# A change to a kernel

A Trainium2 kernel in raw Bass. Each change is traced through the code before it is run; then its result is given, and at the end why.

## The inputs

From the reference program:

~~~python
kernel_name = 'mk_flamingo_gated_d1_seqx_r2_9f6bb4'
~~~

The reference program's inputs, by name, type and shape:

~~~text
x: float32 [2, 2048, 512]
ctx_1024: float32 [2, 154, 512]
g_xattn: float32 [1]
g_ffn: float32 [1]
L0_xattn_wq: float32 [512, 1024]
L0_xattn_wk: float32 [512, 1024]
L0_xattn_wv: float32 [512, 1024]
L0_xattn_wo: float32 [1024, 512]
L0_xattn_bo: float32 [512]
L0_xattn_w1: float32 [512, 2048]
L0_xattn_b1: float32 [2048]
L0_xattn_w2: float32 [2048, 512]
L0_xattn_b2: float32 [512]
L0_xattn_ln1_g: float32 [512]
L0_xattn_ln1_b: float32 [512]
L0_xattn_ln2_g: float32 [512]
L0_xattn_ln2_b: float32 [512]
L0_ffn_Wg: float32 [8, 512]
L0_ffn_W1: float32 [8, 512, 2048]
L0_ffn_b1: float32 [8, 2048]
L0_ffn_W2: float32 [8, 2048, 512]
L0_ffn_b2: float32 [8, 512]
~~~

## The kernel

This version passes the check below. Parts that the changes do not touch are left out, as marked.

~~~python
from contextlib import ExitStack
import concourse.bass as bass
from concourse import mybir
F32 = mybir.dt.float32
F16 = mybir.dt.float16
I32 = mybir.dt.int32
U32 = mybir.dt.uint32
ALU = mybir.AluOpType
ACT = mybir.ActivationFunctionType
AX = mybir.AxisListType.X
P = 128
RSQRT_MAGIC = 1597463007.0
EPS = 1e-5
L2_FLOOR = 1e-24
WS = 256.0
XS = 64.0
HS = 32.0
QK_BACK = 1.0 / (WS * XS)
Y_BACK = 1.0 / (WS * HS)
RAW_RING = 4
DENSE_RING = 3
MW_RING = 4
class Chain:
    def __init__(self, eng, sem):
        self.eng, self.sem, self.n = eng, sem, 0
    def __call__(self, ins):
        self.n += 1
        ins.then_inc(self.sem, 1)
    def wait(self):
        if self.n:
            self.eng.wait_ge(self.sem, self.n)
    def reset(self):
        self.wait()
        if self.n:
            self.eng.sem_clear(self.sem)
# ... lines 36 to 49 stand in the diff
    return [(e[0], 0, int(e[1])) for e in order.split()]
def prologue_schedule():
    front = first_front()
    def upto(name, j):
        n = front.index((name, 0, j)) + 1
        out = front[:n]
        del front[:n]
        return out
    out = [("P", i) for i in range(4)] + [("t", i) for i in range(3)] + [("P", i) for i in range(4, 8)]
    out += [("c", 0), ("K", 0)] + [("P", i) for i in range(8, 12)]
    out += [("K", 1), ("V", 0), ("X", 0), ("V", 1), ("K", 2), ("V", 2)] + upto("C", 0)
    out += [("m", 0), ("m", 1), ("m", 2), ("m", 3)] + upto("A", 1)
    out += [("W", n) for n in range(4)] + upto("C", 1) + [("W", n) for n in range(4, 8)] + upto("A", 2)
    out += [("W", 8), ("W", 9)] + upto("C", 2) + [("W", 10)] + upto("A", 3) + [("W", 11), ("W", 12)]
    out += upto("C", 3) + [("W", 13)] + upto("G", 1) + [("W", 14), ("W", 15)]
    out += upto("E", 3) + [("X", 1)] + upto("G", 2) + [("w", i) for i in range(3)] + upto("F", 3)
# ... lines 66 to 96 stand in the diff
def phase_events(g):
# ... lines 98 to 114 stand in the diff
            for off, name in ((0, "a"), (2, "B"), (2, "C"), (4, "d"), (7 + j % 2, "F"), (11, "g")):
                put(b + off, (name, g + 1, j))
                if g in (5, 6) and name == "F":
                    put(b + off, ("kc", 0, 4 * (g - 5) + j))
                    put((12, 17, 23, 28)[j], ("k", 0, 4 * (g - 5) + j))
            if j == 0 and g:
                put(1, ("Q", g + 1, 0))
            if j < 3:
                put(START[j + 1] - 3, ("N", g + 1, j + 1))
                put(START[j + 1] - 3 + (j > 0), ("Q", g + 1, j + 1))
    if g + 2 < DENSE:
        for j in range(4):
# ... lines 127 to 142 stand in the diff
        for j in range(4):
            put(j, ("Y", 7, j))
        put(4, ("y", 7))
        for j in range(4):
            put(5 + j // 2, ("Z", 7, j))
        put(8, ("H", 7, 0))
# ... lines 149 to 192 stand in the diff
CONV, CONV_AT, CONV_USE = conversions()
def build(nc, t):
    x_d, ctx_d = t["x"], t["ctx_1024"]
    B, S, D = x_d.shape
    CTX = ctx_d.shape[1]
    INNER = t["L0_xattn_wq"].shape[1]
    MLP = t["L0_xattn_w1"].shape[1]
    E = t["L0_ffn_Wg"].shape[0]
    K = D // P
    CT = INNER // P
    FT = MLP // P
    HD = 64
    NT = B * S // P
    TB = S // P
    CHUNKS = NT // 4
    HALF = CHUNKS // 2
    TOPK = 256
    REST = CTX - P
    assert (D, INNER, MLP, E, B, CHUNKS, 4 * FT * 2) == (512, 1024, 2048, 8, 2, DENSE, 128)
# ... lines 212 to 218 stand in the diff
    PLAN = [phase_events(g) for g in range(PHASES)]
    def walk():
        for g in range(PHASES):
            for p in range(SLOTS):
                yield from PLAN[g][p]
    AUX_ORDER = [e for e in PRO if e[0] in AUX] + [e for e in walk() if e[0] in AUX]
    U = {e: n for n, e in enumerate(AUX_ORDER)}
    A = {e: n for n, e in enumerate(e for e in AUX_ORDER if e[0] in AUX_ACT)}
    TURN = {e[1:]: n for n, e in enumerate(e for e in walk() if e[0] == "T")}
    PRO_FRONT = {("F", 0, j) for j in range(4)} | {("G", 0, j) for j in range(4)}
    LISTS = [e for e in walk() if e[0] == "M"]
    LIST_AT = {e[1:]: n for n, e in enumerate(LISTS)}
    for c in range(CHUNKS):
        for j in range(4):
            assert U["C", c, j] == U["B", c, j] + 1
    def batches(g):
        return (0, 1) if g < DENSE else ITEMS[g - DENSE][1]
    def tokens(g):
        return 4 * P if len(batches(g)) == 2 else 2 * P
    def x_half(g):
# ... lines 239 to 245 stand in the diff
    evacs, held = 0, {}
    for g in range(PHASES):
        bank_free[g] = {q: held.get(q) for q in y_banks(g)}
        for q in y_banks(g):
            evacs += 1
            EVAC[g, q] = held[q] = evacs
    SCATTERED, turns = {}, [0] * 4
    for i in range(len(ITEMS)):
        SCATTERED[i] = list(turns)
        for q in turn_tiles(i):
# ... lines 256 to 262 stand in the diff
            r = CONV[CONV_USE[g, m]][2]
            if r is not None:
                RING_END[r] = g * FT + 2 * s + 2
    with ExitStack() as ctx:
        def sb(name, shape, dt=F32):
            return ctx.enter_context(nc.sbuf_tensor("sb_" + name, shape, dt))
        def sem(name):
            return ctx.enter_context(nc.semaphore(name))
        WQP = sb("wq_wp0", [P, 4 * 4096], F16)
        WP1 = sb("wp1", [P, 2 * 4096], F16)
        W1 = sb("w1", [P, 2 * 8192], F16)
        W2 = sb("w2", [P, 2 * 8192], F16)
        def cols(ap, at, n, k):
            return ap[:, at:at + n].rearrange("p (k n) -> p k n", k=k)
        wq = [cols(WQP, i * 4096, 4096, K) for i in range(2)]
        wp = [[cols(WQP, 8192 + i * 4096, 4096, CT) for i in range(2)],
              [cols(WP1, i * 4096, 4096, CT) for i in range(2)]]
        w1 = [cols(W1, i * 8192, 8192, K) for i in range(2)]
        w2 = [cols(W2, i * 8192, 8192, FT) for i in range(2)]
        wk = [cols(W2, i * 4096, 4096, K) for i in range(2)]
# ... lines 283 to 312 left out
        def z_slot(c, j):
            return z_at[j if c == CHUNKS - 1 else j % 2]
        def zT_slot(c, j):
            return zT_at[j % 2 if c == CHUNKS - 1 else 0]
        ctx_t = [z[:, 0, :], z[:, 1, :], zT[:, :, :].rearrange("p k n -> p (k n)")]
        draw = ctx_t
        ident = sb("ident", [P, P])
# ... lines 320 to 339 left out
        tile_id = sb("tile_id", [P, NT // B])
        logit = sb("logit", [P, NT, E])
        prob = sb("prob", [P, NT, E])
        smx = sb("smx", [P, 2, TB])
# ... lines 344 to 349 left out
        lists = sb("lists", [P, 2, 2])
# ... lines 351 to 356 left out
        rep = [wp1f[:, 0:2048], rows[:, 2:6, :].rearrange("p i n -> p (i n)")]
# ... lines 358 to 366 left out
        onehot = QREG[:, :].bitcast(F16).rearrange("p (i n) -> p i n", i=TB)
# ... lines 368 to 370 left out
        def prob_of(b):
            return prob[:, b * TB:(b + 1) * TB, :]
# ... lines 373 to 375 left out
        py = ctx.enter_context(nc.psum_tensor("py", [P, 4, 512], F32))
        ph = ctx.enter_context(nc.psum_tensor("ph", [P, 2, 512], F32))
        pa = ctx.enter_context(nc.psum_tensor("pa", [P, 2, 512], F32))
        def bank_for(e):
            if e in PRO_FRONT:
                return ph[:, "GF".index(e[0]), :]
            return pa[:, U[e] % 2, :]
# ... lines 383 to 412 left out
        xn_ready = sem("xn_ready")
        acc_ready = sem("acc_ready")
        pe_aux = sem("pe_aux")
        act_aux = sem("act_aux")
        aux_done = sem("aux_done")
        sq_used = sem("sq_used")
        x_hi, x_lo, s_xT = sem("x_high"), sem("x_split"), sem("x_turned")
        q_hi, q_lo, s_qT = sem("q_high"), sem("q_split"), sem("q_turned")
        n_hi, n_lo, s_nT = sem("xn_high"), sem("xn_split"), sem("xn_turned")
        t_hi, t_lo, s_tT = sem("token_high"), sem("token_split"), sem("token_turned")
        s_wst = sem("wp1_stored")
        s_wld = sem("wp1_loaded")
        h_ready = sem("h_ready")
        gelu_done = sem("gelu_done")
        h_high = sem("h_high")
        h_split = sem("h_split")
        s2_done = sem("s2_done")
        y_evac = sem("y_evac")
        z_ready = sem("z_ready")
        s_out = [[sem(f"xa_stored{i}{j}") for j in range(4)] for i in range(2)]
        s_zst = [sem(f"z_stored{j}") for j in range(2)]
        dve = sem("dve_chain")
# ... lines 435 to 442 stand in the diff
        tk_oh = sem("topk_onehot")
        tk_ids = sem("topk_ids")
        s_mw = [[sem(f"mw{w}_loaded{i}") for i in range(2)] for w in (1, 2)]
        mw_hi = sem("mw_hi")
        mw_lo = sem("mw_lo")
        s_mb2 = [sem(f"mb2_loaded{i}") for i in range(2)]
        s_g = [sem(f"gathered{q}") for q in range(4)]
        s_sc = [sem(f"scattered{q}") for q in range(4)]
        GATHERED, seen = {}, [0] * 4
        for i in range(len(ITEMS)):
            for q in turn_tiles(i):
                seen[q] += 1
                GATHERED[i, q] = 16 * seen[q]
        def rows_of(w, k):
            return w[k * P:(k + 1) * P, :]
        pieces = []
        for w_d, w_s in ((t["L0_xattn_wk"], wk), (t["L0_xattn_wv"], wv), (t["L0_xattn_wq"], wq)):
            for k in range(K):
                pieces.append((rows_of(w_d, k), [w_s[i][:, k, :] for i in range(2)]))
        KV_PIECES, Q_PIECES = 2 * K, 3 * K
# ... lines 463 to 507 left out
        def _(sp):
# ... lines 509 to 522 left out
            def load_group(n):
                e, m, _ = CONV[n]
                if n == 0:
                    sp.wait_ge(tk_cnt, STEPS)
                elif n == 1:
                    for s in (s_xT, s_qT, s_nT):
                        sp.wait_ge(s, 16 * 4 * (CHUNKS - 1))
# ... lines 530 to 535 left out
            for b in range(B):
                sp.dma_start(ctx_t[b], ctx_d[b, 0:P, :]).then_inc(s_ctx, 16)
            sp.wait_ge(s_ctxz, 1)
            for b in range(B):
# ... lines 540 to 575 left out
            def store_z(c, j):
                sp.wait_ge(z_ready, 4 * c + j + 1)
                at = row0(c % HALF, j)
                sp.dma_start(z_rows[c // HALF][at:at + P, :], z_slot(c, j)).then_inc(s_zst[j % 2], 16)
            def load_b2(i):
                if i >= 2:
                    sp.wait_ge(y_evac, EVAC[DENSE + i - 2, y_banks(DENSE + i - 2)[-1]])
                else:
                    sp.wait_ge(xh_ready, 4 * CHUNKS)
                e = ITEMS[i][0]
                sp.dma_start(mb2[i % 2], t["L0_ffn_b2"][e:e + 1, :].broadcast_to([P, D])).then_inc(s_mb2[i % 2], 16)
            def turn_x(c, j):
                n, before = 4 * (c - 1) + j, 4 * c + j - 1
                sp.wait_ge(x_lo, n + 1)
                sp.wait_ge(pe_aux, U["C", before // 4, before % 4] + 1)
                sp.dma_start_transpose(out=xT[:, :, :, :].rearrange("p h k n -> p (h k) n"), in_=x_parts).then_inc(s_xT, 16)
            def turn_q(c, j):
                n, before = 4 * (c - 1) + j, 4 * c + j - 1
                sp.wait_ge(q_lo, n + 1)
                sp.wait_ge(pe_aux, U["F", before // 4, before % 4] + 1)
                sp.dma_start_transpose(out=qT[:, :, :, :].rearrange("p h c n -> p (h c) n"), in_=q_parts).then_inc(s_qT, 16)
            def both_parts(buf):
                return ARENA[:, buf * 4096 + 2048:buf * 4096 + 4096].bitcast(F16).rearrange("p (k n) -> p k n", k=2 * K)
            def turn_xn(c, j):
                sp.wait_ge(n_lo, 4 * (c - 1) + j + 1)
                if c >= 2:
                    sp.wait_ge(h_ready, FT * (c - 1))
                sp.dma_start_transpose(out=both_parts(c % 2)[:, :, j * P:(j + 1) * P], in_=n_parts).then_inc(s_nT, 16)
            def turn_tokens(i, q):
                buf, at = x_half(DENSE + i)
                at += P * turn_tiles(i).index(q)
                sp.wait_ge(t_lo, TURN[i, q] + 1)
# ... lines 608 to 621 stand in the diff
                if 1 <= g <= DENSE:
                    store_xa(g - 1)
                if g >= DENSE:
                    load_b2(g - DENSE)
                for p in range(SLOTS):
                    if g == 0 and p % 2 == 1:
                        for i in ((6, 7, 8) if p == 1 else (p + 6, p + 7)):
                            if i < len(dense):
                                load_dense(i)
                    for name, *i in PLAN[g][p]:
                        if name == "Z":
                            store_z(*i)
                        if name == "a":
                            turn_x(*i)
                        if name == "d":
                            turn_q(*i)
                        if name == "g":
# ... lines 639 to 646 stand in the diff
                            load_group(i[0] + 2)
                if g == HALF - 2:
                    sp.wait_ge(s_wst, 16)
                    sp.wait_ge(pe_aux, U["F", HALF - 1, 3] + 1)
                    sp.dma_start(WQP[:, 8192:16384], wp_rows).then_inc(s_wld, 16)
                if g == DENSE - 2:
                    load_group(0)
                    load_group(1)
            for q in range(4):
                sp.wait_ge(s_sc[q], 16 * SCATTERED[len(ITEMS)][q])
        @block.gpsimd
        def _(pool):
            ch = Chain(pool, s_poolc)
            pool.memset(ctx_t[2], 0.0).then_inc(s_ctxz, 1)
            ch(pool.memset(ident[:, :], 0.0))
            ch(pool.memset(ones16[:, :], 1.0))
            ch(pool.iota(tile_id[:, :], pattern=[[P, TB]], base=0, channel_multiplier=1,
                         allow_small_or_imprecise_dtypes=True))
            ch(pool.memset(below16[:, :], 1.0))
            pool.iota(iota16[:, :], pattern=[[1, TOPK]], base=0, channel_multiplier=0,
                      allow_small_or_imprecise_dtypes=True).then_inc(s_pool0, 1)
            ch.wait()
            pool.affine_select(out=ident[:, :], in_=ident[:, :], compare_op=ALU.not_equal, fill=1.0,
# ... lines 670 to 676 left out
            for i in (2, 3):
                pool.memset(vctx[i], 0.0).then_inc(s_pool0, 1)
            pool.wait_ge(s_crow, 1)
            for i in range(3):
                pool.wait_ge(ctx_norm, i + 1)
                ch(pool.tensor_tensor(ctx_t[i], ctx_t[i], g1r, ALU.mult))
                ch.wait()
                pool.tensor_tensor(ctx_t[i], ctx_t[i], b1r, ALU.add).then_inc(ctx_aff, 1)
            def norm_affine(c, j):
                pool.wait_ge(normed, 4 * c + j + 1)
                ch(pool.tensor_tensor(xh, xh, g1r, ALU.mult))
                ch.wait()
                pool.tensor_tensor(xh, xh, b1r, ALU.add).then_inc(xh_ready, 1)
            def add_bo(c, j):
                pool.wait_ge(q_made, 4 * c + j + 1)
                pool.tensor_tensor(qb[:, j % 2, :], qb[:, j % 2, :], bor, ALU.add).then_inc(qb_ready, 1)
            def x1_affine(c, j):
                a = acc[c % 2][:, j, :]
                pool.wait_ge(x_used, 4 * c + j + 1)
                pool.tensor_tensor(a, a, tb2r, ALU.add).then_inc(acc_ready, 1)
                pool.wait_ge(xn_norm, 4 * c + j + 1)
                ch(pool.tensor_tensor(xn[:, :], xn[:, :], g2r, ALU.mult))
                ch.wait()
                pool.tensor_tensor(xn[:, :], xn[:, :], b2r, ALU.add).then_inc(xn_ready, 1)
            def gather(i):
                e, of = ITEMS[i]
                pool.wait_ge(tk_ids, max(LIST_AT[e, b] for b in of) + 1)
                for s in range(2):
                    pool.wait_ge(s_zst[s], 32 * (HALF if of == (0,) else CHUNKS))
                for n, q in enumerate(turn_tiles(i)):
                    if i < 2:
                        pool.wait_ge(x_used, 4 * CHUNKS)
                    else:
                        before = max(k for k in range(i) if q in turn_tiles(k))
                        pool.wait_ge(t_lo, TURN[before, q] + 1)
                    at = 2 * of[0] + n
                    pool.indirect_dma_start(
                        out=zg[:, q, :], out_offset=None, in_=z_rows[at // 2][:, :],
                        in_offset=bass.IndirectOffsetOnAxis(ap=ids[:, e, at:at + 1], axis=0),
                        bounds_check=S - 1, oob_is_err=False).then_inc(s_g[q], 16)
            def scatter(i):
                e, of = ITEMS[i]
                if i == 0:
                    for j in range(4):
                        for k in range(2):
                            pool.wait_ge(s_out[k][j], 16 * HALF)
                for q in range(4):
                    if SCATTERED[i][q]:
                        pool.wait_ge(s_sc[q], 16 * SCATTERED[i][q])
                for n, (q, y) in enumerate(zip(turn_tiles(i), out_tiles(i))):
                    at = 2 * of[0] + n
                    pool.wait_ge(y_evac, EVAC[DENSE + i, y_banks(DENSE + i)[n]])
                    ch(pool.tensor_tensor(y, y, gs[:, e, at:at + 1].broadcast_to([P, D]), ALU.mult))
                    ch.wait()
                    pool.indirect_dma_start(
                        out=out_rows[:, :], out_offset=bass.IndirectOffsetOnAxis(ap=rows_out[:, e, at:at + 1], axis=0),
                        in_=y, in_offset=None, bounds_check=B * S - 1, oob_is_err=True,
                        compute_op=ALU.add).then_inc(s_sc[q], 16)
            def event(name, *i):
                if name == "N":
                    norm_affine(*i)
                elif name == "Q":
                    add_bo(*i)
                elif name == "F":
                    x1_affine(*i)
                elif name == "gather":
                    gather(*i)
            pool.wait_ge(s_crow, 2)
            norm_affine(0, 0)
            add_bo(0, 0)
            pool.wait_ge(pe_kv, KV["V", 2, 1] + 1)
            pool.memset(mT[:, :, :, :].rearrange("p b c n -> p (b c n)"), 0.0).then_inc(s_mz, 1)
            for e in first_front():
                event(*e)
            norm_affine(1, 0)
            add_bo(1, 0)
            for g in range(PHASES):
                for p in range(SLOTS):
                    for e in PLAN[g][p]:
                        event(*e)
                if g >= DENSE:
                    scatter(g - DENSE)
                ch.reset()
        @block.scalar
        def _(act):
            def piece_hi(i):
                act.wait_ge(s_raw[i % RAW_RING], 16 * (i // RAW_RING + 1))
                dst = pieces[i][1][0]
                act.activation(dst, raw_view(i), ACT.Copy, scale=WS).then_inc(raw_hi, 1)
            def dense_hi(i):
# ... lines 767 to 784 left out
            def aux_hi(e, dst, scale=1.0):
                src = bank_for(e)
                act.wait_ge(pe_aux, U[e] + 1)
# ... lines 788 to 790 left out
            def square(e, n):
                act.wait_ge(pe_aux, U[e] + 1)
                if n:
                    act.wait_ge(sq_used, n)
                act.activation(sq[:, :], bank_for(e), ACT.Square).then_inc(act_aux, 1)
            def event(e):
# ... lines 797 to 799 left out
                elif name in ("B", "C"):
# ... lines 801 to 806 left out
                elif name == "a":
                    n = 4 * i[0] + i[1] - 4
                    act.wait_ge(xh_ready, n + 5)
                    act.wait_ge(s_xT if n else s_wst, 16 * max(n, 1))
                    act.activation(x_parts[:, 0:D], xh, ACT.Copy).then_inc(x_hi, 1)
                elif name == "d":
                    n = 4 * i[0] + i[1] - 4
                    act.wait_ge(aux_done, U["C", *i] + 1)
                    act.wait_ge(s_qT if n else s_wst, 16 * max(n, 1))
                    act.activation(q_parts[:, 0:INNER], QREG[:, 0:INNER], ACT.Copy).then_inc(q_hi, 1)
                elif name == "g":
                    n = 4 * i[0] + i[1] - 4
                    act.wait_ge(xn_ready, n + 5)
                    act.wait_ge(s_nT if n else s_wst, 16 * max(n, 1))
                    act.activation(n_parts[:, 0:D], xn[:, :], ACT.Copy).then_inc(n_hi, 1)
                elif name == "T":
# ... lines 823 to 826 left out
                    else:
                        act.wait_ge(s_xT, 16 * 4 * (CHUNKS - 1))
                    if n == 4:
                        act.wait_ge(pe_aux, U["L", CHUNKS - 1, 3] + 1)
                    act.activation(t_parts[:, 0:D], zg[:, i[1], :], ACT.Copy, scale=XS).then_inc(t_hi, 1)
                elif name == "ex":
                    act.wait_ge(tk_sub, i[0] + 1)
                    act.activation(prob_of(i[0]), prob_of(i[0]), ACT.Exp).then_inc(tk_exp, 1)
                elif name == "v":
                    group_hi(i[0])
            def gelu(g, s):
# ... lines 838 to 844 left out
                else:
                    bias = b1m_of(ITEMS[g - DENSE][0], f_of(g, s))
# ... lines 847 to 852 left out
            def group_hi(n):
                e, m, r = CONV[n]
                if r is None:
                    act.wait_ge(h_ready, (CHUNKS - 1) * FT + 2 * m + 2)
                elif r >= MW_RING:
                    act.wait_ge(s2_done, RING_END[r - MW_RING])
                elif r >= 2:
                    act.wait_ge(pe_aux, U["F", CHUNKS - 1, 3] + 1)
                act.wait_ge(s_mw[0][n % 2], 16 * (n // 2 + 1))
                act.activation(conv_up(n)[0], raw_up(n), ACT.Copy, scale=WS).then_inc(mw_hi, 1)
                if r is None:
                    act.wait_ge(s2_done, (CHUNKS - 1) * FT + 2 * m + 2)
# ... lines 865 to 879 left out
            for g in range(PHASES):
# ... lines 881 to 890 left out
                if g + 1 < PHASES:
                    gelu(g + 1, 0)
        @block.vector
        def _(v):
# ... lines 895 to 918 left out
            def aux_lo(e, hi, lo, scale=None):
                src = bank_for(e)
                v.wait_ge(act_aux, A[e] + 1)
                if scale is None:
                    TT(lo, bank(src, lo), hi, ALU.subtract).then_inc(aux_done, 1)
                else:
                    STT(lo, bank(src, lo), scale, hi, ALU.mult, ALU.subtract).then_inc(aux_done, 1)
# ... lines 926 to 929 left out
            def normalise_heads(sums, n_sq, src, dst, scale, free):
# ... lines 931 to 933 left out
                for h in range(2):
                    TT(dst[h].rearrange("p (h d) -> p h d", d=HD),
                       src[h].rearrange("p (h d) -> p h d", d=HD),
                       nwt[:, 1, 8 * h:8 * h + 8].unsqueeze(2).broadcast_to([P, 8, HD]),
# ... lines 938 to 969 left out
            def add_attention(e):
                _, c, j = e
                x1, a = qb[:, j % 2, :], acc[c % 2][:, j, :]
                v.wait_ge(pe_aux, U[e] + 1)
                v.wait_ge(qb_ready, 4 * c + j + 1)
                STT(x1, bank_for(e), QK_BACK, x1, ALU.mult, ALU.add).then_inc(aux_done, 1)
                v.wait_ge(aux_done, U[e] + 1)
# ... lines 977 to 1019 left out
            def make_z(c, j):
                if c == CHUNKS - 1:
                    v.wait_ge(s_zst[j % 2], 32 * c)
                elif c or j >= 2:
                    v.wait_ge(s_zst[j % 2], 32 * c + 16 * (j // 2))
                TS(z_slot(c, j), acc[c % 2][:, j, :], mv3[:, j, 0:1], stat[:, 4, j:j + 1],
                   ALU.subtract, ALU.mult).then_inc(z_ready, 1)
            def shifted(b):
                n = U["L", HALF * b + HALF - 1, 3]
                v.wait_ge(aux_done, n + 1)
                lg = logit[:, b * TB:(b + 1) * TB, :]
                ch(v.tensor_reduce(smx[:, 0, :], lg, AX, ALU.max))
                ch.wait()
                TT(prob_of(b), lg, smx[:, 0, :].unsqueeze(2).broadcast_to([P, TB, E]),
                   ALU.subtract).then_inc(tk_sub, 1)
            def softmax(b):
                v.wait_ge(tk_exp, b + 1)
                ch(v.tensor_reduce(smx[:, 1, :], prob_of(b), AX, ALU.add))
                ch.wait()
                ch(v.reciprocal(smx[:, 0, :], smx[:, 1, :]))
                ch.wait()
                TT(prob_of(b), prob_of(b), smx[:, 0, :].unsqueeze(2).broadcast_to([P, TB, E]),
                   ALU.mult).then_inc(tk_prob, 1)
            T, cand, taken = (bits[:, i:i + 1] for i in range(3))
            def shift_of(k):
# ... lines 1045 to 1066 stand in the diff
                TS(taken, bank_for(e)[:, 0:1], -1.0, float(1 << shift_of(k)), ALU.add, ALU.mult).then_inc(aux_done, 1)
                v.wait_ge(aux_done, U[e] + 1)
                ch.wait()
                ch(TT(T, T, taken, ALU.bitwise_or))
                ch.wait()
                if k + 1 < STEPS:
                    ch(TT(cand, T, steps[:, k + 1:k + 2], ALU.bitwise_or))
            def by_tile(a):
                return a.rearrange("p (t e) -> p t e", t=TB)
            def mark(e):
                b = e[1]
                cs = slice(b * TB * E, (b + 1) * TB * E)
                v.wait_ge(pe_aux, U[e] + 1)
                T3 = by_tile(bank_for(e)[:, 0:P])
                TT(by_tile(masks[:, 0, :]), prob_of(b), T3, ALU.is_gt)
                TT(by_tile(masks[:, 1, :]), prob_of(b), T3, ALU.is_equal).then_inc(aux_done, 1)
                ch(v.tensor_copy(by_tile(vals[:, cs, 0]), tile_id[:, :].unsqueeze(2).broadcast_to([P, TB, E])))
                ch(TS(ps, prob_of(b).rearrange("p t e -> p (t e)"), 2.0 ** 14, None, ALU.mult))
                ch.wait()
                ch(v.tensor_copy(vals[:, cs, 1], ps))
                ch.wait()
                ch(TT(vals[:, cs, 2], ps, vals[:, cs, 1], ALU.subtract))
            def positions(e):
                b = e[1]
                cs = slice(b * TB * E, (b + 1) * TB * E)
                v.wait_ge(pe_aux, U[e] + 1)
                src = bank_for(e)
                ch(TS(need[:, :], src[:, 256:256 + E], -1.0, float(TOPK), ALU.mult, ALU.add))
                v.tensor_copy(pre, src[:, 0:256].rearrange("p (g c) -> p g c", g=2)).then_inc(aux_done, 1)
                v.wait_ge(aux_done, U[e] + 1)
                ch.wait()
                need3 = need[:, :].unsqueeze(1).broadcast_to([P, TB, E])
# ... lines 1099 to 1110 left out
            def one_hots(e, b, n4):
                at = LIST_AT[e, b]
                if n4 == 0 and at:
                    v.wait_ge(pe_aux, U[LISTS[at - 1]] + 1)
                for n in range(4 * n4, 4 * n4 + 4):
                    c = (b * TB + n) * E + e
                    o = TS(onehot[:, n, :], iota16[:, :], pos[:, c:c + 1], None, ALU.is_equal)
                o.then_inc(tk_oh, 1)
            def lists_out(ev):
                _, e, b = ev
                v.wait_ge(pe_aux, U[ev] + 1)
                src = bank_for(ev)[:, 0:6].rearrange("p (h v) -> p h v", v=3)
                ch(v.tensor_copy(ids[:, e, 2 * b:2 * b + 2], src[:, :, 0]))
                ch(TS(rows_out[:, e, 2 * b:2 * b + 2], src[:, :, 0], float(b * S), None, ALU.add))
                v.tensor_copy(lists[:, :, :], src[:, :, 1:3]).then_inc(aux_done, 1)
                v.wait_ge(aux_done, U[ev] + 1)
                o = gs[:, e, 2 * b:2 * b + 2]
                ch(TT(o, lists[:, :, 0], lists[:, :, 1], ALU.add))
                ch.wait()
                TS(o, o, 2.0 ** -14, gate[:, 5:6], ALU.mult, ALU.mult).then_inc(tk_ids, 1)
            def event(e):
# ... lines 1132 to 1144 left out
                elif name in ("B", "C"):
                    sum_squares(e, int(name == "C"))
                    if name == "C":
                        normalise_heads(sq_used, 8 * i[0] + 2 * i[1] + 2, [bank_for(("B", *i)), bank_for(e)],
                                        [qn[:, h, :] for h in range(2)], 1.0 / (XS * XS), aux_done)
# ... lines 1150 to 1156 left out
                elif name == "Y":
# ... lines 1158 to 1160 left out
                elif name == "Z":
                    make_z(*i)
                elif name == "H":
                    v.wait_ge(pe_aux, U[e] + 1)
                    if tuple(i) == (CHUNKS - 1, 1):
                        v.wait_ge(s_tT, 16 * TURN[1, 3] + 16)
                    dst = zT_slot(*i)
                    v.tensor_copy(dst, bank(bank_for(e), dst)).then_inc(aux_done, 1)
                elif name == "L":
                    v.wait_ge(pe_aux, U[e] + 1)
                    v.tensor_copy(logit[:, 4 * i[0] + i[1], :], bank_for(e)[:, 0:E]).then_inc(aux_done, 1)
                elif name == "s1":
                    shifted(*i)
                elif name == "s2":
                    softmax(*i)
                elif name == "pt":
                    start_search(e)
                elif name == "kc":
# ... lines 1179 to 1181 left out
                elif name == "th":
                    v.tensor_copy(thrT, T.bitcast(F32).broadcast_to([P, P])).then_inc(tk_thr, 1)
                elif name == "tt":
                    mark(e)
                elif name == "cp":
                    positions(e)
                elif name == "O":
                    one_hots(*i)
                elif name == "M":
# ... lines 1191 to 1197 left out
                elif name == "T":
# ... lines 1199 to 1212 left out
            def dense_out(c):
                v.wait_ge(s2_done, c * FT + FT)
                v.wait_ge(acc_ready, c * 4 + 4)
# ... lines 1216 to 1332 left out
            for g in range(PHASES):
# ... lines 1334 to 1347 left out
                if g + 1 < PHASES:
# ... lines 1349 to 1351 left out
        def _(pe):
            mm, tr = pe.matmul, pe.transpose
            PASSES = ((0, 0), (0, 1), (1, 0))
            def free_bank(e):
                if U[e] >= 2:
                    pe.wait_ge(aux_done, U[e] - 1)
            def transposes(src, out):
                for k in range(K):
                    n = tr(out[:, k * P:(k + 1) * P], src[:, k * P:(k + 1) * P], ident[:, :])
                n.then_inc(pe_aux, 1)
# ... lines 1362 to 1366 left out
            def hidden(g, s):
# ... lines 1368 to 1370 left out
                buf, at = x_half(g)
# ... lines 1372 to 1380 left out
                split_product(ph[:, s % 2, 0:N], w_of, lambda b, k: xnT[buf][b][:, k, at:at + N], K).then_inc(h_ready, 1)
# ... lines 1382 to 1398 left out
            def event(e):
# ... lines 1400 to 1402 left out
                out = bank_for(e)
                if e not in PRO_FRONT:
                    free_bank(e)
                elif i[1]:
                    pe.wait_ge(aux_done, U[name, 0, i[1] - 1] + 1)
# ... lines 1408 to 1410 left out
                elif name in ("B", "C"):
# ... lines 1412 to 1414 left out
                    else:
                        pe.wait_ge(aux_done, U["A", *i] + 1)
                    split_product(out, lambda a, k: xT[:, a, k, :],
                                  lambda b, k: wq[b][:, k, h * 512:(h + 1) * 512], K).then_inc(pe_aux, 1)
                elif name in ("D", "E"):
                    pe.wait_ge(aux_done, U["C", *i] + 1)
                    transposes(qn[:, int(name == "E"), :], out)
                elif name == "F":
                    if i[0]:
                        pe.wait_ge(s_qT, 16 * (4 * i[0] + i[1] - 3))
                    else:
                        pe.wait_ge(aux_done, U["E", *i] + 1)
                    if i[0] == HALF:
                        pe.wait_ge(s_wld, 16)
                    split_product(out, lambda a, k: qT[:, a, k, :], lambda b, k: wp[0][b][:, k, :], CT).then_inc(pe_aux, 1)
                elif name == "G":
                    pe.wait_ge(xn_ready, 4 * i[0] + i[1] + 1)
                    transposes(xn, out)
                elif name == "H":
                    pe.wait_ge(z_ready, 4 * i[0] + i[1] + 1)
                    transposes(z_slot(*i), out)
                elif name == "L":
                    pe.wait_ge(aux_done, U["H", *i] + 1)
                    src = zT_slot(*i)
                    for k in range(K):
                        x = mm(out[:, 0:E], src[:, k, :], wgT[:, k, :], start=(k == 0), stop=(k == K - 1))
# ... lines 1441 to 1447 stand in the diff
                elif name == "tt":
                    pe.wait_ge(tk_thr, i[0] + 1)
                    tr(out[:, 0:P], thrT, ident[:, :]).then_inc(pe_aux, 1)
                elif name == "cp":
                    pe.wait_ge(aux_done, U["tt", i[0]] + 1)
                    ranks(out, masks)
                elif name == "M":
                    one_list(e, out)
            def ranks(out, mk):
                mt = mk.rearrange("p g (t e) -> p g t e", t=TB)
                for n in range(TB):
                    mm(out[:, 256:256 + E], ones16[:, :], mt[:, 0, n, :], start=(n == 0), stop=(n == TB - 1))
                mm(out[:, 0:256], below16[:, :], mk.rearrange("p g c -> p (g c)"), start=True, stop=False,
                   skip_group_check=True)
                pre4 = out[:, 0:256].rearrange("p (g t e) -> p g t e", g=2, t=TB)
                for n in range(TB - 1):
                    x = mm(pre4[:, :, n + 1:TB, :], ones16[:, :],
                           mt[:, :, n:n + 1, :].broadcast_to([P, 2, TB - 1 - n, E]),
                           start=False, stop=(n == TB - 2), skip_group_check=True)
                x.then_inc(pe_aux, 1)
            def one_list(ev, out):
                _, e, b = ev
                pe.wait_ge(tk_oh, 4 * LIST_AT[e, b] + 4)
                for h in range(2):
                    for n in range(TB):
                        x = mm(out[:, 3 * h:3 * h + 3], onehot[:, n, h * P:(h + 1) * P],
                               vals[:, (b * TB + n) * E + e, :], start=(n == 0), stop=(n == TB - 1))
                x.then_inc(pe_aux, 1)
# ... lines 1476 to 1480 left out
            def kv_piece(name, i):
                if name == "c":
                    outs = [kv_bank(name, n) for n in range(3)]
                    pe.wait_ge(s_const, 16 * 9)
                    tr(outs[0][:, 0:P], b1raw[:, 0, :], ident[:, :]).then_inc(pe_kv, 1)
                    tr(outs[1][:, 0:FT], b1raw[0:FT, 1, :], ident[0:FT, 0:FT]).then_inc(pe_kv, 1)
                    for k in range(K):
                        x = tr(outs[2][:, k * E:(k + 1) * E], wgraw[:, k * P:(k + 1) * P], ident[0:E, 0:E])
                    x.then_inc(pe_kv, 1)
                elif name == "t":
                    out = kv_bank(name, i)
                    pe.wait_ge(ctx_aff, i + 1)
                    for k in range(K):
                        x = tr(out[:, k * P:(k + 1) * P], ctx_t[i][:, k * P:(k + 1) * P], ident[:, :])
# ... lines 1495 to 1519 left out
            for e in PRO:
                if e[0] in ("c", "t", "K", "V", "m", "W"):
                    kv_piece(*e)
                elif e[0] in AUX:
                    if e == ("B", 0, 0):
# ... lines 1525 to 1528 left out
            pe.wait_ge(kv_done, KV["W", B * CT - 1] + 1)
            pe.wait_ge(aux_done, U["G", 0, 3] + 1)
            hidden(0, 0)
            for g in range(PHASES):
# ... lines 1533 to 1542 left out
                elif g + 1 < PHASES:
                    i = g + 1 - DENSE
                    pe.wait_ge(s_tT, 16 * TURN[i, turn_tiles(i)[-1]] + 16)
                if g + 1 < PHASES:
# ... lines 1547 to 1551 left out
def kernel(**inputs):
# ... lines 1553 to 1558 left out
    for name in _INS:
        a = _np.ascontiguousarray(inputs[name])
        arrays[f"in_{name}_dram"] = a
        tensors[name] = nc.dram_tensor(f"in_{name}_dram", a.shape, _mybir.dt.from_np(a.dtype),
                                       kind="ExternalInput").ap()
    tensors["out"] = nc.dram_tensor("out_0_dram", (2, 2048, 512), _mybir.dt.float32, kind="ExternalOutput").ap()
# ... lines 1565 to 1567 left out
~~~

## The check

Each version is built for the chip and then run in the instruction-level simulator with its race detector on. The run must end, and the outputs must be finite and agree with the reference within bounds. A version can fail by a data race, a semaphore race, a deadlock, NaN or inf, wrong values, a read of memory that it has not written, or a refusal by the build. The simulator fills memory that was never written with NaN and refuses most reads of bytes that still belong to an earlier tile.

## Change 1, to the kernel above

~~~diff
--- before.py
+++ after.py
@@ -36,14 +36,16 @@
         self.n = 0
 DENSE = 8
 SLOTS = 32
-ITEMS = [(0, (0,)), (1, (0,)), (0, (1,)), (1, (1,))] + [(e, (0, 1)) for e in range(2, 8)]
+HALVES = 6
+HALF_DENSE = 4
+ITEMS = [(0, (0,)), (1, (0,)), (2, (0,)), (2, (1,)), (0, (1,)), (1, (1,))] + [(e, (0, 1)) for e in range(3, 8)]
 PHASES = DENSE + len(ITEMS)
 GROUPS = 8
 STEPS = 8
 AUX = {"A", "B", "C", "D", "E", "F", "G", "H", "L", "pt", "k", "tt", "cp", "M"}
 AUX_ACT = {"A", "B", "C", "D", "E", "G"}
 START = (0, 5, 11, 16)
-ROUTE = (5, 10, 16, 21)
+ROUTE = (10, 16, 21, 26)
 def first_front():
     order = ("A0 N1 Q1 B0 C0 D0 E0 A1 N2 B1 C1 F0 Q2 D1 E1 A2 N3 B2 C2 G0 F1 Q3 D2 E2 A3 "
              "B3 C3 G1 F2 D3 E3 G2 F3 G3")
@@ -66,31 +68,34 @@
     out += [("w", 3)] + front + [("w", 4), ("w", 5)]
     return out
 def turn_tiles(i):
-    return [2 * (i % 2), 2 * (i % 2) + 1] if i < 4 else [0, 1, 2, 3]
+    return [2 * (i % 2), 2 * (i % 2) + 1] if i < HALVES else [0, 1, 2, 3]
 def conversions():
     order = [(1, 0, 0), (1, 1, 1), (0, 0, None), (0, 1, None), (0, 2, None), (1, 2, 2), (0, 3, None), (1, 3, 3)]
     order += [(0, m, None) for m in range(4, GROUPS)]
     at = {(DENSE - 1, s): [n] for n, s in enumerate((1, 3, 5, 8, 12, 14, 17, 19, 21, 25, 29))}
     at[DENSE, 3] = [11]
-    use = {(DENSE, m): order.index((0, m, None)) for m in range(GROUPS)}
-    use.update({(DENSE + 2, m): order.index((0, m, None)) for m in range(GROUPS)})
+    use = {(DENSE + i, m): order.index((0, m, None)) for i in (0, 4) for m in range(GROUPS)}
     use.update({(DENSE + 1, m): order.index((1, m, m)) for m in range(4)})
     ring = 4
-    def load(e, m, g, slot):
+    def load(e, m, g, slot, *used):
         nonlocal ring
         order.append((e, m, ring))
         at.setdefault((g, slot), []).append(len(order) - 1)
         ring += 1
-        return len(order) - 1
+        for i in used:
+            use[DENSE + i, m] = len(order) - 1
     for m in range(4, 8):
-        use[DENSE + 1, m] = load(1, m, DENSE + 1, (5, 9, 13, 20)[m - 4])
-        use[DENSE + 3, m] = use[DENSE + 1, m]
+        load(1, m, DENSE + 1, (5, 9, 13, 17)[m - 4], 1)
+    for m in range(8):
+        load(2, m, DENSE + (1 if m < 3 else 2), (21, 25, 29, 1, 5, 9, 13, 17)[m], 2, *((3,) if m >= 4 else ()))
     for m in range(4):
-        use[DENSE + 3, m] = load(1, m, DENSE + 3, 4 * (m + 2))
-    for g in range(DENSE + 4, PHASES):
+        load(2, m, DENSE + 3, (5, 9, 13, 17)[m], 3)
+    for m in range(8):
+        load(1, m, DENSE + (3 if m < 3 else 4 if m == 3 else 5), (21, 25, 29, 1, 5, 9, 13, 17)[m], 5)
+    for g in range(DENSE + HALVES, PHASES):
         e = ITEMS[g - DENSE][0]
         for m in range(GROUPS):
-            use[g, m] = load(e, m, *((g - 1, 24 + 4 * m) if m < 2 else (g, 4 * (m - 2))))
+            load(e, m, *((g - 1, 24 + 4 * m) if m < 2 else (g, 4 * (m - 2))), g - DENSE)
     return order, at, use
 def group_order(g):
     return [4, 5, 6, 7, 0, 1, 2, 3] if g == DENSE + 3 else list(range(GROUPS))
@@ -98,17 +103,29 @@
     at = [[] for _ in range(SLOTS)]
     def put(p, *events):
         at[p] += events
+    def lists(e, b, p):
+        for n in range(4):
+            put(p + n, ("O", e, b, n))
+        put(p + 6, ("M", e, b))
     if g == DENSE - 1:
         put(3, ("th", 0))
         put(6, ("tt", 0))
         put(8, ("cp", 0))
     if 1 <= g < DENSE:
-        put(1, *[("Y", g - 1, j) for j in range(4)])
-        put(3, ("y", g - 1))
+        for j in range(4):
+            put(3 + j, ("Y", g - 1, j))
+        put(8, ("y", g - 1))
         for j in range(4):
             put(ROUTE[j] - 2, ("Z", g - 1, j))
             put(ROUTE[j], ("H", g - 1, j))
-            put(ROUTE[j] + 1, ("L", g - 1, j))
+            put(ROUTE[j] + 2, ("L", g - 1, j))
+    if g == HALF_DENSE:
+        put(29, ("s1", 0), ("ex", 0), ("s2", 0))
+        put(30, ("pt", 0, 0))
+        put(31, ("pt", 0, 1))
+    if g == HALF_DENSE + 1:
+        put(0, ("pt", 0, 2))
+        put(1, ("pt", 0, 3))
     if g + 1 < DENSE:
         for j in range(4):
             b = START[j]
@@ -127,16 +144,12 @@
             put((10, 16, 22, 27)[j], ("R", g + 2, j))
         put(28, ("S", g + 2))
         put(29, ("s", g + 2), ("N", g + 2, 0))
-        pass
-    if g == 4:
-        put(26, ("s1", 0), ("ex", 0), ("s2", 0))
-        put(28, ("pt", 0))
     if g == DENSE - 1:
-        for n in range(4):
-            put(9 + n, ("O", 0, 0, n))
-            put(14 + n, ("O", 1, 0, n))
-        put(14, ("M", 0, 0), ("gather", 0))
-        put(19, ("M", 1, 0), ("gather", 1))
+        lists(0, 0, 9)
+        lists(1, 0, 14)
+        lists(2, 0, 20)
+        put(15, ("gather", 0))
+        put(20, ("gather", 1))
         for n, p in enumerate((23, 24, 27, 28)):
             put(p, ("T", n // 2, n))
     if g == DENSE:
@@ -149,44 +162,52 @@
         put(9, ("H", 7, 1), ("L", 7, 0))
         put(10, ("H", 7, 2), ("L", 7, 1))
         put(11, ("H", 7, 3), ("L", 7, 2))
-        put(12, ("L", 7, 3), ("s1", 1), ("ex", 1), ("s2", 1))
-        put(14, ("pt", 1))
+        put(12, ("L", 7, 3))
+        put(14, ("s1", 1), ("ex", 1), ("s2", 1))
+        for n in range(4):
+            put(16 + n, ("pt", 1, n))
     for k in range(STEPS):
-        for s, name in ((20 + 3 * k, "kc"), (22 + 3 * k, "k")):
+        for s, name in ((20 + 6 * k, "kc"), (24 + 6 * k, "k")):
             if g == DENSE + s // SLOTS:
                 put(s % SLOTS, (name, 1, k))
-    if g == DENSE + 1:
-        put(11, ("th", 1))
-        put(13, ("tt", 1))
-        put(15, ("cp", 1))
-        put(18, ("O", 0, 1, 0), ("O", 0, 1, 1))
-        put(19, ("O", 0, 1, 2), ("O", 0, 1, 3))
-        put(22, ("M", 0, 1), ("gather", 2))
-        put(28, ("T", 2, 0))
-        put(29, ("T", 2, 1))
-    if g == DENSE + 2:
-        for n in range(4):
-            put(n, ("O", 1, 1, n))
-        put(6, ("M", 1, 1), ("gather", 3))
-        put(17, ("T", 3, 2))
-        put(19, ("T", 3, 3))
-        for b in range(2):
-            for n in range(4):
-                put(10 + 10 * b + 2 * n, ("O", 2, b, n))
-            put(20 + 11 * b, ("M", 2, b))
-    if g >= DENSE + 3:
-        i = g - DENSE
-        e = ITEMS[i][0]
+    i = g - DENSE
+    if i == 1:
+        put(0, ("gather", 2))
+        put(12, ("T", 2, 0))
+        put(14, ("T", 2, 1))
+    if i == 2:
+        put(4, ("th", 1))
+        put(5, ("tt", 1))
+        put(7, ("cp", 1))
+        lists(2, 1, 9)
+        put(15, ("gather", 3))
+        lists(0, 1, 16)
+        put(23, ("T", 3, 2))
+        put(25, ("T", 3, 3))
+        lists(1, 1, 25)
+    if i == 3:
+        put(0, ("gather", 4), ("gather", 5))
+        put(12, ("T", 4, 0))
+        put(14, ("T", 4, 1))
+    if i == 4:
+        lists(3, 0, 0)
+        lists(3, 1, 8)
+        put(15, ("gather", 6))
+        put(18, ("T", 5, 2))
+        put(20, ("T", 5, 3))
+    if i == 5:
+        for q in range(4):
+            put(14 + 4 * q, ("T", 6, q))
+        lists(4, 0, 0)
+        lists(4, 1, 8)
+    if i >= HALVES:
         if i + 1 < len(ITEMS):
             put(0, ("gather", i + 1))
             for q in range(4):
                 put(13 + 3 * q, ("T", i + 1, q))
-        if i >= 3 and i + 2 < len(ITEMS):
-            e = ITEMS[i + 2][0]
+        if i + 2 < len(ITEMS):
             for b in range(2):
-                for n in range(4):
-                    put(16 + 8 * b + n, ("O", e, b, n))
-                put(24 + 4 * b, ("M", e, b))
+                lists(ITEMS[i + 2][0], b, 15 + 9 * b)
     for p in range(SLOTS):
         put(p, *[("v", n) for n in CONV_AT.get((g, p), [])])
     return at
@@ -212,7 +233,6 @@
     x_rows = x_d.rearrange("b s d -> (b s) d")
     out_rows = t["out"].rearrange("b s d -> (b s) d")
     z_rows = [nc.dram_tensor(f"z_scratch{b}", (S, D), F32, kind="Internal").ap() for b in range(B)]
-    prob_rows = [nc.dram_tensor(f"prob_scratch{b}", (P, P), F32, kind="Internal").ap() for b in range(B)]
     wp_rows = nc.dram_tensor("wp_scratch", (P, 8192), F16, kind="Internal").ap()
     W1_d, W2_d = t["L0_ffn_W1"], t["L0_ffn_W2"]
     PRO = prologue_schedule()
@@ -239,7 +259,7 @@
         if g < DENSE:
             return g % 2, 0
         i = g - DENSE
-        return (i // 2, 2 * P * (i % 2)) if i < 4 else (i % 2, 0)
+        return (i // 2 % 2, 2 * P * (i % 2)) if i < HALVES else ((i + 1) % 2, 0)
     def y_banks(g):
         return [0, 1, 2, 3] if tokens(g) == 4 * P else turn_tiles(g - DENSE)
     EVAC, bank_free = {}, {}
@@ -256,7 +276,7 @@
             turns[q] += 1
     SCATTERED[len(ITEMS)] = list(turns)
     def staging(i):
-        return (i // 2, i % 2) if i < 4 else (i % 2, None)
+        return (i // 2 % 2, i % 2) if i < HALVES else ((i + 1) % 2, None)
     RING_END = {}
     for g in range(DENSE, PHASES):
         for s, m in enumerate(group_order(g)):
@@ -435,8 +455,6 @@
         tk_sub = sem("topk_shifted")
         tk_exp = sem("topk_exp")
         tk_prob = sem("topk_prob")
-        s_pst = [sem(f"topk_stored{b}") for b in range(B)]
-        s_rep = [sem(f"topk_spread{b}") for b in range(B)]
         tk_cnt = sem("topk_counts")
         tk_thr = sem("topk_threshold")
         tk_pos = sem("topk_positions")
@@ -608,14 +626,6 @@
                 readers = [g for g in range(DENSE + i) if x_half(g)[0] == buf and 0 <= at - x_half(g)[1] < tokens(g)]
                 sp.wait_ge(h_ready, FT * (readers[-1] + 1))
                 sp.dma_start_transpose(out=both_parts(buf)[:, :, at:at + P], in_=t_parts).then_inc(s_tT, 16)
-            def spread(b):
-                sp.wait_ge(aux_done, U["pt", b] + 1)
-                sp.dma_start(prob_rows[b], rep[b][:, 0:P]).then_inc(s_pst[b], 16)
-                sp.wait_ge(s_pst[b], 16)
-                by_expert = prob_rows[b].rearrange("(t e) n -> e t n", e=E)
-                for c in range(P // E):
-                    sp.dma_start(rep[b][c * E:(c + 1) * E, :].rearrange("p (t n) -> p t n", t=TB),
-                                 by_expert).then_inc(s_rep[b], 16)
             sp.wait_ge(kv_done, KV["W", B * CT - 1] + 1)
             sp.dma_start(wp_rows, WP1[:, :]).then_inc(s_wst, 16)
             for g in range(PHASES):
@@ -639,8 +649,6 @@
                             turn_xn(*i)
                         if name == "T":
                             turn_tokens(*i)
-                        if name == "pt":
-                            spread(*i)
                         if name == "F" and i[0] + 1 < CHUNKS:
                             load_x(i[0] + 1, i[1])
                         if name == "v" and i[0] + 2 < len(CONV):
@@ -1045,22 +1053,23 @@
                 return 4 * (STEPS - 1 - k)
             def compare(b, k):
                 if k == 0:
-                    v.wait_ge(s_rep[b], 16 * (P // E))
+                    v.wait_ge(aux_done, U["pt", b, 3] + 1)
                 ch.wait()
                 ch(TS(trash[b], rep[b], (cand if k else steps[:, 0:1]).bitcast(F32), None,
                       ALU.is_ge, ALU.add, accum_out=count[:, :]))
                 ch.wait()
                 TS(enough[:, 0:1], count[:, :], float(TOPK), None, ALU.is_ge).then_inc(tk_cnt, 1)
             def start_search(e):
-                b = e[1]
+                _, b, n = e
                 v.wait_ge(pe_aux, U[e] + 1)
                 if b:
                     v.wait_ge(xn_ready, 4 * CHUNKS)
                     v.wait_ge(acc_ready, 4 * CHUNKS)
                 else:
                     v.wait_ge(s_wst, 16)
-                ch(v.memset(T, 0))
-                v.tensor_copy(rep[b][:, 0:P], bank_for(e)[:, 0:P]).then_inc(aux_done, 1)
+                if n == 0:
+                    ch(v.memset(T, 0))
+                v.tensor_copy(rep[b][:, 512 * n:512 * n + 512], bank_for(e)).then_inc(aux_done, 1)
             def search_step(e):
                 _, b, k = e
                 v.wait_ge(pe_aux, U[e] + 1)
@@ -1441,7 +1450,10 @@
                     x.then_inc(pe_aux, 1)
                 elif name == "pt":
                     pe.wait_ge(tk_prob, i[0] + 1)
-                    tr(out[:, 0:P], prob_of(i[0]).rearrange("p t e -> p (t e)"), ident[:, :]).then_inc(pe_aux, 1)
+                    for n in range(4):
+                        every = prob_of(i[0])[:, 4 * i[1] + n, :].unsqueeze(1).broadcast_to([P, P // E, E])
+                        x = tr(out[:, n * P:(n + 1) * P], every, ident[:, :])
+                    x.then_inc(pe_aux, 1)
                 elif name == "k":
                     pe.wait_ge(tk_cnt, i[0] * STEPS + i[1] + 1)
                     mm(out[:, 0:1], same16[:, :], enough[:, 0:1], start=True, stop=True).then_inc(pe_aux, 1)
~~~

### Trace

1. The diff in order.
 - Constants: `ITEMS` gains half items (`HALVES = 6`), `PHASES` grows from 18 to 19, and `ROUTE` moves from (5,10,16,21) to (10,16,21,26).
 - `turn_tiles` and `conversions`: zg tiles, converted-weight ring indices, `RING_END`.
 - `phase_events`: slots for Y, y, Z, H, L, pt, kc, k, lists, gathers and T.
 - DRAM `prob_rows`, `s_pst`, `s_rep` and `spread` go.
 - `x_half` and `staging`: buffers for six half items.
 - `compare` and `start_search`: `rep[b]` is filled by four DVE copies, gated by aux_done.
 - PE `pt`: four fp32 transposes of a broadcast view per aux bank.

2. Ring. Rings 0..3 hold (1,0..3) and 4..7 hold (1,4..7). Rings 8..15 hold (2,0..7), 16..19 hold (2,0..3) again, 20..27 hold (1,0..7), and expert 3 starts at 28. Could a load wait on its own consumer?
 - First trip: ring 8 at phase 9, slot 21 needs ring 4, which is position 4 of item 1, at `s2_done` 9·16+10. Those steps belong to slots 16..19.
 - Middle trip: ring 16 at phase 11, slot 5 needs ring 12, position 0 of item 3 under `group_order` [4,5,6,7,0,..]. Its steps sit in slots 0..3.
 - Last of the half items: ring 27 at phase 13, slot 17 needs ring 23, position 3, slots 12..15.
 Each load comes after its predecessor's last use and before its own. No cycle is seen here.

3. xnT halves. Items 0..7 map to (0,0), (0,256), (1,0), (1,256), (0,0), (0,256), (1,0), (0,0). `turn_tokens` recomputes `readers`: T(2,*) waits h_ready 128, T(4,*) waits 16·9, and T(6,2) waits for item 3 at 16·12. Each wait lies in an earlier phase than its T. The halves close.

4. Gathers. `gather 6` sits at phase 12, slot 15, and waits `t_lo` for T(5,3), which is at slot 20. Does Pool block something that T(5) needs? Gather 5 was issued in phase 11 and Pool has no event in between, so Pool only waits. Gather 2, with `of == (0,)`, waits s_zst at 32·4, which covers batch 0. Item 3 reads `at = 2+n`, so z_rows[1], behind 32·8.

5. Search fill. For `every`, partition r·8+e of the transpose holds expert e of tile 4·i+n. `rep[b][:, 512*n:512*n+512]` takes tiles 4n..4n+3, the layout the removed DMA made. Four outputs of 128 fp32 fill one 2 KiB bank exactly. Who writes `rep` before its first read? `compare` waits for `U["pt", b, 3] + 1`. For batch 0 the pt events occupy phase 4, slots 30 and 31, and phase 5, slots 0 and 1, before kc at phase 5, slot 7. For batch 1 they occupy phase 8, slots 16..19, before kc at slot 20. The removed s_rep wait is replaced. The Trainium skill does not say whether the builder takes a 3-D transpose input.

6. Lists in phase 7. O(1,0,0) at slot 14 waits for M(0,0), now at slot 15. On PE, M(0,0) needs tk_oh 4 (slot 12) and aux_done through H(6,0) (slot 10). Whether PE needs DVE work between slots 14 and 15 depends on the left-out loop bodies, so this stays open and carries no verdict.

7. Routing. In phase g, Z(g-1, j) now sits at `ROUTE[j] - 2` = 8, 14, 19, 24, where it was 3, 8, 14, 19. Y sits at 3..6 and y at 8, put before Z at 8. H is at 10, 16, 21, 26 and L at 12, 18, 23, 28, so L(j) is issued before H(j+1) and zT is not overwritten early. That part holds.

8. Is the accumulator still intact when Z reads it? `make_z` reads `acc[c % 2][:, j, :]` with c = g-1. In the same phase, `(7 + j % 2, "F")` places F(g+1, j) at START[j] + 7 + j%2 = 7, 13, 18, 24. Chunk g+1 has the parity of chunk g-1, so the tile is the same.
 - Before the change Z at 3, 8, 14, 19 preceded F at 7, 13, 18, 24 for every j.
 - Now j=0 has F at 7 and Z at 8, j=1 has 13 and 14, and j=2 has 18 and 19. Only j=3 shares slot 24, with Z put first.

9. First failing trip: phase 1, j=0. F(2,0) at slot 7 makes Pool run `x1_affine(2,0)`: `a = acc[c % 2][:, j, :]` is acc[0][:,0,:], then `pool.wait_ge(x_used, 4 * c + j + 1)` (9) and `pool.tensor_tensor(a, a, tb2r, ALU.add).then_inc(acc_ready, 1)`. DVE reaches Z(0,0) at slot 8, and `TS(z_slot(c, j), acc[c % 2][:, j, :], ...)` reads acc[0][:,0,:].
 Does anything order the two? For c=0 and j=0 `make_z` has no wait at all. The printed acc_ready waits on DVE are in `dense_out` and, for batch 1, `start_search`. Pool's write waits on x_used, not on z_ready. As `x_used` gates Pool on F's own progress, and z_ready 1 comes only after slot 8 on DVE, no printed edge joins Pool's write and DVE's read. The Trainium skill's architecture overview says engines are independent and that unsynced access to the same memory is a real hazard.

10. Could another event close it? `xn_ready`, which follows acc_ready in Pool's program, gates G and "g"; "g" is at slot 11, after slot 8. A later trip, phase 4, j=1: F(5,1) at 13 against Z(3,1) at 14, both on acc[1][:,1,:]. There `s_zst[1]` ≥ 96 orders z stores only. Phase 6, the last with an F, repeats the pattern with chunks 7 and 5. Even with favourable timing, Z would take chunk g+1's tile with chunk g-1's statistics, so z would be wrong too.

11. Weighing. The ring, token halves, gathers and rep fill hold in the printed lines, and the slot 14/15 list order stays open. The accumulator overlap follows from slot numbers alone, starts in phase 1 and recurs in every phase to 6. It is met first as Pool's write of acc[0][:,0,:] unordered with DVE's read, with wrong routing values behind it. The forecast is a data race.

Verdict before the run: it fails with a data race (chance of passing: 6 in 100).

### Result

The version was refused by the build.

~~~text
AssertionError: matmul: the stationary operand (lhsT) lowers to [[256, 128], [0, 16], [1, 8]], which must be a [K, M] pattern with exactly one free dimension (got 3 dims including the partition dim); slice or rearrange lhsT so its free dims merge (the compiler back end: "RHS AP can only have one free dimension")
  line 1577, in kernel: build(nc, tensors)
  line 1360, in build: @block.tensor
  line 1552, in _: event(e)
  line 1455, in event: x = tr(out[:, n * P:(n + 1) * P], every, ident[:, :])
~~~

## Trying a fix

The refusal names the stationary operand of `tr`. In `prob_of(i[0])[:, 4 * i[1] + n, :]` a partition row is 32·8 = 256 elements; `unsqueeze(1).broadcast_to` adds [0, 16] before [1, 8]. Those free dims cannot merge, and lhsT takes one. The change's `every` line set this off. The repair here lays the 16 copies out contiguously before PE reads them. `rep[b]` has room, 16·128 columns, and each pt bank returns over the columns it was made from, so no new buffer is needed. Behind it stands the overlap of steps 8 and 9: Z at 8, 14, 19 follows F at 7, 13, 18. Z must come first. In phase 7, O(1,0,0) at 14 waits for M(0,0) at 15; a deadlock there is only likely, so the later lists move too.

~~~diff
--- before.py
+++ after.py
@@ -46,5 +46,5 @@
 AUX_ACT = {"A", "B", "C", "D", "E", "G"}
 START = (0, 5, 11, 16)
-ROUTE = (10, 16, 21, 26)
+ROUTE = (8, 14, 19, 24)
 def first_front():
     order = ("A0 N1 Q1 B0 C0 D0 E0 A1 N2 B1 C1 F0 Q2 D1 E1 A2 N3 B2 C2 G0 F1 Q3 D2 E2 A3 "
@@ -115,5 +115,5 @@
         for j in range(4):
             put(3 + j, ("Y", g - 1, j))
-        put(8, ("y", g - 1))
+        put(6, ("y", g - 1))
         for j in range(4):
             put(ROUTE[j] - 2, ("Z", g - 1, j))
@@ -147,8 +147,8 @@
     if g == DENSE - 1:
         lists(0, 0, 9)
-        lists(1, 0, 14)
-        lists(2, 0, 20)
+        lists(1, 0, 15)
+        lists(2, 0, 21)
         put(15, ("gather", 0))
-        put(20, ("gather", 1))
+        put(21, ("gather", 1))
         for n, p in enumerate((23, 24, 27, 28)):
             put(p, ("T", n // 2, n))
@@ -1047,6 +1047,16 @@
                 ch(v.reciprocal(smx[:, 0, :], smx[:, 1, :]))
                 ch.wait()
-                TT(prob_of(b), prob_of(b), smx[:, 0, :].unsqueeze(2).broadcast_to([P, TB, E]),
-                   ALU.mult).then_inc(tk_prob, 1)
+                ch(TT(prob_of(b), prob_of(b), smx[:, 0, :].unsqueeze(2).broadcast_to([P, TB, E]),
+                      ALU.mult))
+                if b:
+                    v.wait_ge(xn_ready, 4 * CHUNKS)
+                    v.wait_ge(acc_ready, 4 * CHUNKS)
+                else:
+                    v.wait_ge(s_wst, 16)
+                ch.wait()
+                for n in range(TB):
+                    every = prob_of(b)[:, n, :].unsqueeze(1).broadcast_to([P, P // E, E])
+                    o = v.tensor_copy(rep[b][:, n * P:(n + 1) * P].rearrange("p (r e) -> p r e", e=E), every)
+                o.then_inc(tk_prob, 1)
             T, cand, taken = (bits[:, i:i + 1] for i in range(3))
             def shift_of(k):
@@ -1063,9 +1073,4 @@
                 _, b, n = e
                 v.wait_ge(pe_aux, U[e] + 1)
-                if b:
-                    v.wait_ge(xn_ready, 4 * CHUNKS)
-                    v.wait_ge(acc_ready, 4 * CHUNKS)
-                else:
-                    v.wait_ge(s_wst, 16)
                 if n == 0:
                     ch(v.memset(T, 0))
@@ -1452,6 +1457,6 @@
                     pe.wait_ge(tk_prob, i[0] + 1)
                     for n in range(4):
-                        every = prob_of(i[0])[:, 4 * i[1] + n, :].unsqueeze(1).broadcast_to([P, P // E, E])
-                        x = tr(out[:, n * P:(n + 1) * P], every, ident[:, :])
+                        at = (4 * i[1] + n) * P
+                        x = tr(out[:, n * P:(n + 1) * P], rep[i[0]][:, at:at + P], ident[:, :])
                     x.then_inc(pe_aux, 1)
                 elif name == "k":
~~~

The transposes now read 128 contiguous columns, and `tk_prob` follows the fill; each copy back waits for `pe_aux`. Z falls at 6, 12, 17, 22, before F at 7, 13, 18, 24, while y stays after the last Y. H and L keep their order. Remaining risks are the earlier first write of `rep`, against left-out aliases, other waits in left-out loop bodies, and the many slots and ring loads that the first refusal hid. Passing is somewhat likelier than not. Chance of passing: 66 in 100.

The patched version passed the check.

The run confirms that the build takes `rep[i[0]][:, at:at + P]` as the stationary operand and that the patched version passes in the simulator; it was not run on a chip. The patch cures the refusal. The Z and list moves were not tested alone; the list move guesses at left-out loop bodies. It gives up the later `ROUTE` slots and adds 16 DVE copies per batch, all before the first pt.

## Why change 1 failed

The rule comes from the message: a stationary operand must be a `[K, M]` pattern "with exactly one free dimension". A step of 0 cannot merge with the run of 8 behind it, although the column count is right. The replaced line was protected because it transposed `prob_of(i[0]).rearrange("p t e -> p (t e)")`, whose free dimensions merge into one.

The trace in hindsight. Step 5 reached the right line and let it go. It checked that `every` gives the right layout and that four outputs fill a bank, then left open whether the builder takes a 3-D transpose input. The removed line flattened its input with `rearrange` for the same call, so the operand's form was new and needed a verdict. Step 11 then counted the rep fill among what holds.

Step 4 is also wrong that Pool has no event between gather 5 and gather 6: `scatter(3)` runs at the end of phase 11. The conclusion there does not rest on it.

The fault of steps 8 to 10 was not run, since no program was built. Its slot numbers are right. The patched version does not have it, because `ROUTE[j] - 2` now gives 6, 12, 17, 22, before F for every j. It is a likely second fault, ranked ahead of a certain build refusal.

The list order that step 6 left open is moved in the patched version too, so the pass does not show whether slots 14 and 15 would have deadlocked.

To carry over. When a change gives a matmul or transpose a view with several free dimensions, a broadcast one included, as its stationary operand, write out its [step, count] pairs and check that the free dimensions merge into one; a step-0 dimension over a longer run does not.
